# A change to a kernel

A Trainium2 kernel in raw Bass. Each change is traced through the code before it is run; then its result is given, and at the end why.

## The inputs

From the reference program:

~~~python
kernel_name = 'mk_audio_tower_d1_tok_aud1d768_r4_e3d906'
~~~

The reference program's inputs, by name, type and shape:

~~~text
x: float32 [64, 40000]
L0_tok_mel_filters: float32 [40, 51]
L0_tok_dct: float32 [13, 40]
L0_tok_w_proj: float32 [13, 192]
L0_tok_b_proj: float32 [192]
L0_attn_wq: float32 [192, 192]
L0_attn_bq: float32 [192]
L0_attn_wk: float32 [192, 192]
L0_attn_bk: float32 [192]
L0_attn_wv: float32 [192, 192]
L0_attn_bv: float32 [192]
L0_attn_wo: float32 [192, 192]
L0_ffn_b2: float32 [192]
L0_ffn_W1: int32 [768, 192]
L0_ffn_b1: int32 [768]
L0_ffn_W2: int32 [192, 768]
L0_ffn_gelu_lut: int32 [64]
~~~

## The kernel

This version passes the check below. Parts that the changes do not touch are left out, as marked.

~~~python
from contextlib import ExitStack
import numpy as np
import concourse.bass as bass
from concourse import mybir
F32 = mybir.dt.float32
BF16 = mybir.dt.bfloat16
I32 = mybir.dt.int32
ALU = mybir.AluOpType
ACT = mybir.ActivationFunctionType
AX = mybir.AxisListType.X
BATCH, AUDIO = 64, 40000
FRAME, HOP = 100, 160
FRAMES = 1 + (AUDIO - FRAME) // HOP
BINS = FRAME // 2 + 1
MELS, MFCC = 40, 13
D, HEADS, HD = 192, 12, 16
F = 768
CODES = 64
ROWS = 2
TB = FRAMES // 2
BLOCKS = 2 * ROWS
NT = BLOCKS * TB
STEPS = BATCH // ROWS
DC = D // 2
CH = HEADS // 2
TRIO = 3
GROUPS = HEADS // TRIO
SLOTS = ROWS * GROUPS
FC = F // 128
VW = 32
KEYS = 3 * TB
MASKED = -1e30
LN_EPS = 1e-5
S_IN, W1_S, W2_S, S_G_IN, S_G_OUT = 0.02, 0.01, 0.01, 0.05, 0.01
ZP_G_IN, ZP_G_OUT = -10, -120
ROUND = 12582912.0
NO_STEP = 1000.0
ACT_CHUNKS = (1, 3, 5)
def code_thresholds():
    scale = np.float32(S_IN * W1_S / S_G_IN)
    a = np.arange(-40000, 1, dtype=np.int64)
    code = np.rint(a.astype(np.float32) * scale).astype(np.int64) + ZP_G_IN + 128
    return np.array([a[np.argmax(code >= k)] for k in range(1, CODES)], np.float32)
def constants():
# ... lines 45 to 50 left out
    return {
# ... lines 52 to 56 left out
        "thresholds": np.tile(code_thresholds()[None], (128, 1)),
        "code_numbers": np.tile(np.arange(1, CODES, dtype=np.float32)[None], (128, 1)),
    }
def audio_tower(nc, a, out, steps=STEPS):
    with ExitStack() as ctx:
        def sb(name, shape, dt=F32):
            return ctx.enter_context(nc.sbuf_tensor(name, shape, dt))
        def psum(name, shape):
            return ctx.enter_context(nc.psum_tensor(name, shape, F32))
        def sem(name):
            return ctx.enter_context(nc.semaphore(name))
# ... lines 68 to 70 left out
        front_ps = psum("front_ps", [128, 512])
# ... lines 72 to 89 left out
        wq = sb("wq", [DC, 2, D])
        wk = sb("wk", [DC, 2, D])
# ... lines 92 to 124 left out
        hid = [sb(f"hid{p}", [TB, BLOCKS, D]) for p in range(2)]
# ... lines 126 to 155 left out
        codes_kept = nc.dram_tensor("codes_kept", (steps, DC, 2, NT), BF16, kind="Internal").ap()
# ... lines 157 to 174 left out
        hid_done = sem("hid_done")
        hid_ready = sem("hid_ready")
        stats1_ready = sem("stats1_ready")
# ... lines 178 to 180 left out
        x1_t_ready = sem("x1_t_ready")
        key_done = sem("key_done")
        key_ready = sem("key_ready")
        qry_done = sem("qry_done")
        qry_ready = sem("qry_ready")
# ... lines 186 to 191 left out
        probs_t_dve = sem("probs_t_dve")
        probs_t_act = sem("probs_t_act")
# ... lines 194 to 201 left out
        hid1_ready = sem("hid1_ready")
# ... lines 203 to 211 left out
        above_act = sem("above_act")
        ffn2_done = sem("ffn2_done")
        result_ready = sem("result_ready")
# ... lines 215 to 222 left out
        LOADS = 20
        HEIGHTS = 1 + 2 * (CODES - 1)
        def if_more_steps(eng, rest_pass, last_wait=None):
            more = eng.value_load(rest_steps[0:1, 0:1], min_val=0, max_val=1)
            with eng.If(more > 0):
                with eng.Fori(0, steps) as s:
                    rest_pass(s)
                if last_wait:
                    eng.wait_ge(*last_wait)
        block = ctx.enter_context(nc.Block())
        @block.sync
        def _(sp):
            def load_frames(s, p, n):
                sp.dma_start(frames[p][:], a["x"][bass.ds(s, 1), :, :, 0:FRAME].rearrange(
                    "s b p w -> p (s b) w")).then_inc(frames_in[p], 16)
            def bring(dst, src, done=weights_in):
                sp.dma_start(dst, src).then_inc(done, 16)
# ... lines 240 to 262 left out
            def store(s, p):
                sp.wait_ge(result_ready, 2 * s + 2)
                sp.dma_start(out[bass.ds(s, 1)].rearrange("s b p f -> p (s b) f"),
                             result[p][:]).then_inc(result_free[p], 16)
            def keep_codes(s):
                sp.dma_start(codes_kept[bass.ds(s, 1)].rearrange("s p c n -> p (s c) n"),
                             codes_t[:]).then_inc(kept_out, 16)
            def rest_pass(s):
                sp.wait_ge(kept_out, 16 * steps + 16 * s)
                sp.dma_start(codes_t[:], codes_kept[bass.ds(s, 1)].rearrange("s p c n -> p (s c) n")
                             ).then_inc(rest_in, 16)
                sp.dma_start(result[0][:], out[bass.ds(s, 1)].rearrange("s b p f -> p (s b) f")
                             ).then_inc(rest_in, 16)
                sp.wait_ge(rest_result, s + 1)
                sp.dma_start(out[bass.ds(s, 1)].rearrange("s b p f -> p (s b) f"),
                             result[0][:]).then_inc(kept_out, 16)
            def iteration(s, p, load=True, back=True):
                if load:
                    sp.wait_ge(frames_turned, s + 1)
                    load_frames(s + 2, p, 0)
                if back:
                    store(s - 1, 1 - p)
                    keep_codes(s - 1)
# ... lines 286 to 300 left out
        def _(pe):
            mm = nc.tensor.matmul
            pe.wait_ge(weights_in, 16 * (LOADS + 2))
            mm(front_ps[0:MELS, 0:D], dct[:], w_proj[:], start=True, stop=True).then_inc(setup_mm, 1)
            pe.wait_ge(weight_casts, 1)
            for j in range(FC):
# ... lines 307 to 314 left out
            def frames_turn(s, p, n):
                pe.wait_ge(frames_in[p], 16 * (n + 1))
                if not (isinstance(s, int) and s == 0):
                    pe.wait_ge(val_ready, 2 * s)
                for t in range(BLOCKS):
                    last = nc.tensor.transpose(front_ps[0:FRAME, t * TB:(t + 1) * TB],
                                               frames[p][:, t, :], ident[0:TB, 0:TB])
                last.then_inc(frames_turned, 1)
            def spectrum(s):
                pe.wait_ge(frames_t_ready, s + 1)
                mm(front_ps[0:2 * BINS, 0:NT], fourier[:], frames_t[:],
                   start=True, stop=True).then_inc(spectrum_done, 1)
            def mel(s):
                pe.wait_ge(power_ready, s + 1)
                mm(front_ps[0:MELS, 0:NT], mel_t[:], power[:],
                   start=True, stop=True).then_inc(mel_done, 1)
            def embed(s, half):
                pe.wait_ge(logmel_ready, s + 1)
                if half:
                    pe.wait_ge(hid_ready, 2 * s + 1)
                for t in range(2):
                    tb = 2 * half + t
                    last = mm(front_ps[0:TB, t * D:(t + 1) * D], logmel[:, tb * TB:(tb + 1) * TB],
                              mel_out[:], start=True, stop=True)
                last.then_inc(hid_done, 1)
            def x1_turn(s, c):
                pe.wait_ge(x1_ready, s + 1)
                if c:
                    pe.wait_ge(x1_t_ready, 2 * s + 1)
                for t in range(BLOCKS):
                    last = nc.tensor.transpose(front_ps[0:DC, t * TB:(t + 1) * TB],
                                               x1[:, t, c * DC:(c + 1) * DC], ident[0:TB, 0:TB])
                last.then_inc(x1_turned, 1)
            def project(s, m, w, before, count, done):
                pe.wait_ge(before, count)
                for c in range(2):
                    last = mm(front_ps[0:DC, 0:NT], w[:, c, m * DC:(m + 1) * DC], x1_t[:, c, :],
                              start=(c == 0), stop=(c == 1))
                last.then_inc(done, 1)
            def values(s, half):
                if half:
                    pe.wait_ge(val_ready, 2 * s + 1)
                else:
                    pe.wait_ge(qry_ready, 4 * s + 3)
                for t in range(2):
                    tb = 2 * half + t
                    for c in range(2):
                        last = mm(front_ps[0:TB, t * D:(t + 1) * D],
                                  x1_t[:, c, tb * TB:(tb + 1) * TB], wv[:, c, :],
                                  start=(c == 0), stop=(c == 1))
                last.then_inc(val_done, 1)
            def front_a(s, p, n, k):
                if k == 0:
                    frames_turn(s, p, n)
                elif k == 1:
                    mel(s)
                elif k == 2:
                    embed(s, 1)
                elif k == 4:
                    x1_turn(s, 1)
                elif k == 5:
                    project(s, 1, wk, key_ready, 2 * s + 1, key_done)
                elif k == 6:
                    project(s, 1, wq, qry_ready, 4 * s + 1, qry_done)
                elif k == 7:
                    values(s, 1)
            def front_b(s, p, n, k):
                if k == 0:
                    spectrum(s)
                elif k == 1:
                    embed(s, 0)
                elif k == 3:
                    x1_turn(s, 0)
                elif k == 4:
                    project(s, 0, wk, x1_t_ready, 2 * s + 2, key_done)
                elif k == 5:
                    project(s, 0, wq, key_ready, 2 * s + 2, qry_done)
                elif k == 6:
                    values(s, 0)
            def logits(s, p, k):
                b, g = k // GROUPS, k % GROUPS
                tok0, tok1 = 2 * b * TB, (2 * b + 1) * TB
                if k == 0:
                    pe.wait_ge(val_ready, 2 * s + 2)
                elif k == 2:
                    pe.wait_ge(qry_ready, 4 * s + 4)
                for t in range(TRIO):
                    if not (isinstance(s, int) and s == 0 and k == 0):
                        pe.wait_ge(exp_done, TRIO * (SLOTS * s + k - 1) + t + 1)
                    hd = TRIO * g + t
                    m = hd // CH
                    mm(logits_ps[0:TB, t, TB:KEYS], ident_b[0:TB, 0:TB], causal[:],
                       start=True, stop=False, skip_group_check=True)
                    mm(logits_ps[0:TB, t, 0:2 * TB], qry[p][:, hd, tok1:tok1 + TB],
                       key[p][:, m, tok0:tok0 + 2 * TB], start=False, stop=False,
                       skip_group_check=True)
                    mm(logits_ps[0:TB, t, 2 * TB:KEYS], qry[p][:, hd, tok0:tok0 + TB],
                       key[p][:, m, tok0:tok0 + TB], start=False, stop=True,
                       skip_group_check=True).then_inc(logits_done, 1)
            def probs_turn(s, k, t):
                n = SLOTS * s + k
                bank = (TRIO * k + t) % 2
                pe.wait_ge(exp_done, TRIO * n + t + 1)
                if t == 2:
                    pe.wait_ge(probs_t_dve, n + 1)
                elif not (isinstance(n, int) and n == 0):
                    pe.wait_ge(probs_t_act, 2 * n - 1 + t)
                for j, at in enumerate((1, 0, 2)):
                    last = nc.tensor.transpose(turned_ps[0:TB, bank, at * TB:(at + 1) * TB],
                                               probs[k % 2][:, t, j * TB:(j + 1) * TB],
                                               ident[0:TB, 0:TB])
                last.then_inc(probs_turned, 1)
            def mix(s, p, k):
                b, g = k // GROUPS, k % GROUPS
                n = SLOTS * s + k
                pe.wait_ge(probs_t_dve, n + 1)
                pe.wait_ge(probs_t_act, 2 * n + 2)
                if g % 2 == 0 and not (isinstance(n, int) and n == 0):
                    pe.wait_ge(mixed_raw_ready, 4 * s + k // 2)
                for t in range(TRIO):
                    hd = TRIO * g + t
                    p_t = probs_t[k % 2]
                    at = (g % 2) * 2 * TB
                    rows = slice(VW * t, VW * (t + 1))
                    mm(mixed_ps[rows, at:at + TB], val[p][:, 2 * b + 1, hd, :],
                       p_t[:, t, 0:TB], start=True, stop=False, skip_group_check=True)
                    last = mm(mixed_ps[rows, at:at + 2 * TB], val[p][:, 2 * b, hd, :],
                              p_t[:, t, TB:KEYS], start=False, stop=True, skip_group_check=True)
                if g % 2:
                    last.then_inc(mixed_done, 1)
            def turn_back(s, c2):
                pe.wait_ge(mixed_raw_ready, 4 * s + c2 + 1)
                if c2:
                    pe.wait_ge(mixed_ready, 4 * s + c2)
                later = not (isinstance(s, int) and s == 0)
                if c2 == 0 and later:
                    pe.wait_ge(hid1_ready, 2 * s)
                elif c2 == 1 and later:
                    pe.wait_ge(above_dve, 3 * s - 1)
                elif c2 == 2:
                    pe.wait_ge(hid1_ready, 2 * s + 1)
                    if later:
                        pe.wait_ge(result_ready, 2 * s - 1)
                elif c2 == 3 and later:
                    pe.wait_ge(result_ready, 2 * s)
                w = TRIO * VW
                for q in range(2):
                    for o in range(2):
                        last = nc.tensor.transpose(
                            back_ps[0:TB, (2 * q + o) * w:(2 * q + o + 1) * w],
                            mixed_raw[:, o, (1 - q) * TB:(2 - q) * TB], ident[0:w, 0:w])
                last.then_inc(mixed_back, 1)
            def mixed_turn(s, b):
                pe.wait_ge(mixed_ready, 4 * s + 2 * b + 2)
                if b == 0 and not (isinstance(s, int) and s == 0):
                    pe.wait_ge(above_dve, 3 * s)
                for c in range(2):
                    for q in range(2):
                        last = nc.tensor.transpose(
                            back_ps[0:DC, (2 * c + q) * TB:(2 * c + q + 1) * TB],
                            mixed[:, q, c * DC:(c + 1) * DC], ident[0:TB, 0:TB])
                last.then_inc(mixed_turned, 1)
            def attn_out(s, b):
                pe.wait_ge(mixed_t_ready, 2 * s + b + 1)
                for q in range(2):
                    for c in range(2):
                        last = mm(back_ps[0:TB, q * D:(q + 1) * D],
                                  mixed_t[:, c, q * TB:(q + 1) * TB], wo[:, c, :],
                                  start=(c == 0), stop=(c == 1))
                last.then_inc(attn_done, 1)
# ... lines 485 to 496 left out
            def ffn1(s, j, attend):
                if j == 0:
                    pe.wait_ge(codes_t_ready, s + 1)
                elif j % 2:
                    pe.wait_ge(above_dve, 3 * s + j // 2 + 1)
                else:
                    pe.wait_ge(above_act, 3 * s + j // 2)
                if attend and j == 3:
                    pe.wait_ge(mixed_ready, 4 * (s + 1) + 2)
                elif attend and j == 5:
                    pe.wait_ge(hid1_ready, 2 * (s + 1) + 1)
                for c in range(2):
                    last = mm(back_ps[:, 0:NT], w1[:, c, j * 128:(j + 1) * 128], codes_t[:, c, :],
                              start=(c == 0), stop=(c == 1))
                last.then_inc(ffn1_done, 1)
            def ffn2(s, half, attend):
                if half:
                    pe.wait_ge(result_ready, 2 * s + 1)
                    if attend:
                        pe.wait_ge(mixed_ready, 4 * (s + 1) + 3)
                else:
                    pe.wait_ge(above_dve, 3 * s + 3)
                    pe.wait_ge(above_act, 3 * s + 3)
                for t in range(2):
                    tb = 2 * half + t
                    for j in range(FC):
                        last = mm(back_ps[0:TB, t * D:(t + 1) * D],
                                  above[:, j, tb * TB:(tb + 1) * TB], w2[:, j, :],
                                  start=(j == 0), stop=(j == FC - 1))
                last.then_inc(ffn2_done, 1)
            def back_a(s, k, attend, back):
                if back:
                    if k == 1:
                        turn_back(s - 1, 3)
                    elif k == 2:
                        attn_out(s - 1, 1)
                    elif k == 4:
                        ffn1(s - 1, 0, attend)
                    elif k == 7:
                        ffn2(s - 1, 0, attend)
                if attend:
                    if k == 3:
                        turn_back(s, 0)
                    elif k == 5:
                        turn_back(s, 1)
                    elif k == 6:
                        mixed_turn(s, 0)
            def back_b(s, k, attend, back):
                if attend:
                    if k == 6:
                        attn_out(s, 0)
                    elif k == 7:
                        turn_back(s, 2)
                if back:
                    if k == 4:
                        ffn1(s - 1, 1, attend)
                    elif k == 5:
                        ffn1(s - 1, 3, attend)
            def back_c(s, k, attend, back):
                if back:
                    if k == 1:
                        mixed_turn(s - 1, 1)
                    elif k == 3:
                        codes_turn(s - 1, attend)
                    elif k == 4:
                        ffn1(s - 1, 2, attend)
                    elif k == 5:
                        ffn1(s - 1, 4, attend)
                    elif k == 6:
                        ffn1(s - 1, 5, attend)
                    elif k == 7:
                        ffn2(s - 1, 1, attend)
            def iteration(s, p, n, front=True, attend=True, back=True):
                for k in range(SLOTS):
                    ps, pk, pp = (s, k - 1, p) if k else (s - 1, SLOTS - 1, 1 - p)
                    lag = (attend and k > 0) or (back and k == 0)
                    if front and k != 4:
                        front_a(s + 1, 1 - p, n, k)
                    if lag:
                        probs_turn(ps, pk, 0)
                        probs_turn(ps, pk, 1)
                    if front and k == 4:
                        front_a(s + 1, 1 - p, n, k)
                    if attend:
                        logits(s, p, k)
                    if lag:
                        probs_turn(ps, pk, 2)
                    back_a(s, k, attend, back)
                    if front and k != 3:
                        front_b(s + 1, 1 - p, n, k)
                    back_b(s, k, attend, back)
                    if lag:
                        mix(ps, pp, pk)
                    back_c(s, k, attend, back)
                    if front and k == 3:
                        front_b(s + 1, 1 - p, n, k)
            iteration(-1, 1, 0, attend=False, back=False)
            iteration(0, 0, 0, back=False)
            with pe.Fori(0, (steps - 2) // 2) as i:
                iteration(2 * i + 1, 1, i + 1)
                iteration(2 * i + 2, 0, i + 1)
            iteration(steps - 1, 1, 0, front=False)
            iteration(steps, 0, 0, front=False, attend=False)
            def rest_pass(s):
                pe.wait_ge(rest_in, 32 * s + 32)
# ... lines 602 to 609 left out
                for tb in range(BLOCKS):
                    bank = (front_ps, back_ps)[tb // 2]
                    for j in range(FC):
                        last = mm(bank[0:TB, (tb % 2) * D:(tb % 2 + 1) * D],
                                  height[:, j, tb * TB:(tb + 1) * TB], w2_f[:, j, :],
                                  start=(j == 0), stop=(j == FC - 1))
                last.then_inc(rest_ffn2, 1)
            pe.wait_ge(result_ready, 2 * steps)
            if_more_steps(pe, rest_pass)
        @block.scalar
        def _(act):
            def power_of(s):
                act.wait_ge(spectrum_done, s + 1)
                nc.scalar.activation(power[:], front_ps[0:2 * BINS, 0:NT],
                                     ACT.Square).then_inc(power_ready, 1)
            def log_of(s):
                act.wait_ge(mel_done, s + 1)
                nc.scalar.activation(logmel[0:MELS, :], front_ps[0:MELS, 0:NT], ACT.Ln,
                                     bias=mel_eps[0:MELS, :]).then_inc(logmel_ready, 1)
            def exp_table(s):
                if not (isinstance(s, int) and s == 0):
                    act.wait_ge(exp_table_in, s)
                nc.scalar.activation(any_exp[:], mel_eps[0:1, :], ACT.Exp
                                     ).then_inc(exp_table_in, 1)
            def keep_hid(s, p, half):
                act.wait_ge(hid_done, 2 * s + half + 1)
                if not (isinstance(s, int) and s < 2):
                    act.wait_ge(hid1_ready, 2 * (s - 2) + half + 1)
                nc.scalar.copy(hid[p][:, 2 * half:2 * half + 2, :],
                               front_ps[0:TB, 0:2 * D].rearrange("p (t d) -> p t d", t=2)
                               ).then_inc(hid_ready, 1)
            def keep_key(s, p, m):
                act.wait_ge(key_done, 2 * s + m + 1)
                nc.scalar.activation(key[p][:, m, :], front_ps[0:DC, 0:NT], ACT.Identity,
                                     bias=bk[:, m:m + 1]).then_inc(key_ready, 1)
            def exponentials(s, k, t):
                n = SLOTS * s + k
                act.wait_ge(max_ready, TRIO * n + t + 1)
                if t == 0:
                    if not (isinstance(n, int) and n < 2):
                        act.wait_ge(probs_turned, TRIO * (n - 1))
                for q, (lo, hi) in enumerate(((2 * TB, KEYS), (0, 2 * TB))):
                    last = nc.scalar.activation(probs[k % 2][:, t, lo:hi], logits_ps[0:TB, t, lo:hi],
                                                ACT.Exp, bias=neg_max[k % 2][:, q, t:t + 1])
                last.then_inc(exp_done, 1)
            def probs_keep(s, k, t):
                act.wait_ge(probs_turned, TRIO * (SLOTS * s + k) + t + 1)
                nc.scalar.copy(probs_t[k % 2][:, t, :], turned_ps[0:TB, (TRIO * k + t) % 2, 0:KEYS]
                               ).then_inc(probs_t_act, 1)
            def raw_keep(s, c2):
                act.wait_ge(mixed_done, 4 * s + c2 + 1)
                if not (isinstance(s, int) and s == 0 and c2 == 0):
                    act.wait_ge(mixed_back, 4 * s + c2)
                nc.scalar.copy(mixed_raw[:].rearrange("p o n -> p (o n)"),
                               mixed_ps[0:TRIO * VW, 0:4 * TB]).then_inc(mixed_raw_ready, 1)
            def mixed_keep(s, b):
                act.wait_ge(mixed_turned, 2 * s + b + 1)
                nc.scalar.copy(mixed_t[:], back_ps[0:DC, 0:4 * TB].rearrange(
                    "p (c n) -> p c n", c=2)).then_inc(mixed_t_ready, 1)
            def signs(s, j):
                act.wait_ge(ffn1_done, FC * s + j + 1)
                nc.scalar.activation(above[:, j, :], back_ps[:, 0:NT], ACT.Sign,
                                     bias=sign_bias[:, j:j + 1]).then_inc(above_act, 1)
            def iteration(s, p, front=True, attend=True, back=True):
                for k in range(SLOTS):
                    ps, pk = (s, k - 1) if k else (s - 1, SLOTS - 1)
                    lag = (attend and k > 0) or (back and k == 0)
                    if front and k == 1:
                        log_of(s + 1)
                    elif front and k == 5:
                        keep_key(s + 1, 1 - p, 1)
                    if attend and k in (3, 5, 7):
                        raw_keep(s, k // 2 - 1)
                    if back and k == 1:
                        raw_keep(s - 1, 3)
                    if lag:
                        probs_keep(ps, pk, 1)
                        probs_keep(ps, pk, 2)
                    if front and k == 0:
                        power_of(s + 1)
                    if front and k == 1:
                        exp_table(s + 1)
                    if attend:
                        exponentials(s, k, 0)
                    if attend and k == 6:
                        mixed_keep(s, 0)
                    if attend:
                        exponentials(s, k, 1)
                    if front:
                        if k == 1:
                            keep_hid(s + 1, 1 - p, 0)
                        elif k == 2:
                            keep_hid(s + 1, 1 - p, 1)
                        elif k == 4:
                            keep_key(s + 1, 1 - p, 0)
                    if back and k == 4:
                        signs(s - 1, 1)
                    if back and k == 5:
                        signs(s - 1, 3)
                    if attend:
                        exponentials(s, k, 2)
                    if back and k == 1:
                        mixed_keep(s - 1, 1)
                    if back and k == 6:
                        signs(s - 1, 5)
            act.wait_ge(pool_setup, 1)
            act.wait_ge(base_ready, 1)
            iteration(-1, 1, attend=False, back=False)
            iteration(0, 0, back=False)
            with act.Fori(0, (steps - 2) // 2) as i:
                iteration(2 * i + 1, 1)
                iteration(2 * i + 2, 0)
            iteration(steps - 1, 1, front=False)
            iteration(steps, 0, front=False, attend=False)
        @block.gpsimd
        def _(pool):
# ... lines 726 to 736 left out
            def inverse_root(var, veps, rstd, chain, at):
                wide = [TB, veps.shape[1]]
                nc.gpsimd.tensor_tensor(veps, var, ln_eps[0:TB, :].to_broadcast(wide),
                                        ALU.add).then_inc(chain, 1)
                pool.wait_ge(chain, at + 1)
                nc.gpsimd.tensor_tensor(rstd, veps, minus_half[0:TB, :].to_broadcast(wide),
                                        ALU.pow).then_inc(chain, 1)
            def root_front(s):
                pool.wait_ge(stats1_ready, 2 * s + 2)
                inverse_root(norm1[:, :, 1], veps1[:], rstd1[:], rstd1_ready, 2 * s)
            def root_back(s, p, b):
# ... lines 748 to 755 left out
            def base_back(s, p, b):
                lo, hi = 2 * b, 2 * b + 2
                if b == 0 and not (isinstance(s, int) and s == 0):
                    pool.wait_ge(result_ready, 2 * s)
                nc.gpsimd.tensor_tensor(hid1_base[:, lo:hi, :], hid1[p][:, lo:hi, :],
                                        base_row[:].unsqueeze(1).to_broadcast([TB, 2, D]),
                                        ALU.add).then_inc(hid1_base_ready, 1)
            def iteration(s, p, front=True, attend=True, back=True):
                if back:
                    root_back(s - 1, 1 - p, 1)
                if front:
                    root_front(s + 1)
                if back:
                    base_back(s - 1, 1 - p, 1)
                if attend:
                    root_back(s, p, 0)
                    base_back(s, p, 0)
# ... lines 773 to 780 left out
        def _(dve):
            v = nc.vector
            chain = [0]
            def link(ins):
                chain[0] += 1
                ins.then_inc(dve_chain, 1)
                dve.wait_ge(dve_chain, chain[0])
# ... lines 788 to 797 left out
            for j in range(FC):
                last = v.tensor_scalar(w2[:, j, :], w2_f[:, j, :], 0.5 if j in ACT_CHUNKS else 1.0,
                                       None, ALU.mult)
            last.then_inc(weight_casts, 1)
            dve.wait_ge(setup_mm, 1)
            v.tensor_copy(mel_out[0:MELS, :], front_ps[0:MELS, 0:D])
            link(v.tensor_tensor(jump[:], lut[:, 1:CODES], lut[:, 0:CODES - 1], ALU.subtract))
            link(v.tensor_scalar(jumps[:], jump[:], 0.0, None, ALU.not_equal))
# ... lines 806 to 825 left out
            link(v.tensor_scalar(base_half[:], base_half[:], S_G_OUT * W2_S, None, ALU.mult))
            v.tensor_tensor(base_row[:], base_half[:], b2[:], ALU.add).then_inc(base_ready, 1)
            def frames_keep(s):
                dve.wait_ge(frames_turned, s + 1)
                v.tensor_scalar(frames_t[:], front_ps[0:FRAME, 0:NT], window[:], None,
                                ALU.mult).then_inc(frames_t_ready, 1)
            def stats_front(s, p):
                for half in range(2):
                    dve.wait_ge(hid_ready, 2 * s + half + 1)
                    for t in (2 * half, 2 * half + 1):
                        last = v.bn_stats(stats1[:, t, :], hid[p][:, t, :])
                last.then_inc(stats1_ready, 1)
            def moments_front(s):
                for t in range(BLOCKS):
                    last = v.bn_aggr(norm1[:, t, :], stats1[:, t, :])
                last.then_inc(stats1_ready, 1)
            def x1_norm(s, p):
                dve.wait_ge(rstd1_ready, 2 * s + 2)
                for t in range(BLOCKS):
                    last = v.tensor_scalar(x1[:, t, :], hid[p][:, t, :], norm1[:, t, 0:1],
                                           rstd1[:, t:t + 1], ALU.subtract, ALU.mult)
                last.then_inc(x1_ready, 1)
            def x1_keep(s, c):
                dve.wait_ge(x1_turned, 2 * s + c + 1)
                v.tensor_copy(x1_t[:, c, :], front_ps[0:DC, 0:NT]).then_inc(x1_t_ready, 1)
            def qry_keep(s, m):
                dve.wait_ge(qry_done, 2 * s + m + 1)
                v.tensor_scalar(qry_all[:, m, :], front_ps[0:DC, 0:NT], bq[:, m:m + 1], None,
                                ALU.add).then_inc(qry_ready, 1)
            def qry_split(s, p, m):
                dve.wait_ge(qry_ready, 4 * s + 2 * m + 1)
                for h in range(CH):
                    last = v.tensor_scalar(qry[p][:, m * CH + h, :], qry_all[:, m, :], own[:, h:h + 1],
                                           None, ALU.mult)
                last.then_inc(qry_ready, 1)
            def val_keep(s, p, half):
                dve.wait_ge(val_done, 2 * s + half + 1)
                for t in range(2):
                    last = v.tensor_tensor(
                        val[p][:, 2 * half + t, :, 0:HD],
                        front_ps[0:TB, t * D:(t + 1) * D].rearrange("p (h d) -> p h d", d=HD),
                        bv[:].rearrange("p (h d) -> p h d", d=HD), ALU.add)
                last.then_inc(val_ready, 1)
            def maxima(s, k):
                for t in range(TRIO):
                    dve.wait_ge(logits_done, TRIO * (SLOTS * s + k) + t + 1)
                    for q, (lo, hi) in enumerate(((2 * TB, KEYS), (0, 2 * TB))):
                        last = v.tensor_reduce(neg_max[k % 2][:, q, t:t + 1],
                                               logits_ps[0:TB, t, lo:hi], AX, ALU.max, negate=True)
                    last.then_inc(max_ready, 1)
            def probs_keep(s, k):
                dve.wait_ge(probs_turned, TRIO * (SLOTS * s + k) + 1)
                v.tensor_copy(probs_t[k % 2][:, 0, :], turned_ps[0:TB, (TRIO * k) % 2, 0:KEYS]
                              ).then_inc(probs_t_dve, 1)
            def divide(s, c2):
                m = c2 % 2
                dve.wait_ge(mixed_back, 4 * s + c2 + 1)
                both = back_ps[0:TB, 0:2 * CH * VW].rearrange("p (q h e) -> p q h e", q=2, e=VW)
                v.reciprocal(inv_sum[:], both[:, :, :, HD]).then_inc(sums_ready, 1)
                dve.wait_ge(sums_ready, 4 * s + c2 + 1)
                v.tensor_tensor(mixed[:, :, m * DC:(m + 1) * DC].rearrange("p q (h d) -> p q h d", d=HD),
                                both[:, :, :, 0:HD],
                                inv_sum[:].unsqueeze(3).to_broadcast([TB, 2, CH, HD]),
                                ALU.mult).then_inc(mixed_ready, 1)
            def attn_keep(s, p, b):
                lo, hi = 2 * b, 2 * b + 2
                dve.wait_ge(attn_done, 2 * s + b + 1)
                v.tensor_tensor(hid1[p][:, lo:hi, :], hid[p][:, lo:hi, :],
                                back_ps[0:TB, 0:2 * D].rearrange("p (t d) -> p t d", t=2),
                                ALU.add).then_inc(hid1_ready, 1)
                dve.wait_ge(hid1_ready, 2 * s + b + 1)
                for t in range(lo, hi):
                    last = v.bn_stats(stats2[:, t, :], hid1[p][:, t, :])
                last.then_inc(stats2_ready, 1)
            def moments_back(b):
                for t in range(2 * b, 2 * b + 2):
                    last = v.bn_aggr(norm2[:, t, :], stats2[:, t, :])
                last.then_inc(stats2_ready, 1)
            def codes_of(s, p, b):
                lo, hi = 2 * b, 2 * b + 2
                dve.wait_ge(rstd2_ready, 6 * s + 3 * b + 3)
                for t in range(lo, hi):
                    last = v.tensor_scalar(x2[:, t, :], hid1[p][:, t, :], norm2[:, t, 0:1],
                                           rstd2[:, t:t + 1], ALU.subtract, ALU.mult)
                last.then_inc(x2_ready, 1)
                dve.wait_ge(x2_ready, 2 * s + b + 1)
                v.tensor_scalar(codes_in[:, lo:hi, :], x2[:, lo:hi, :], ROUND, ROUND,
                                ALU.add, ALU.subtract).then_inc(codes_ready, 1)
            def codes_keep(s):
                dve.wait_ge(codes_turned, s + 1)
                if not (isinstance(s, int) and s == 0):
                    dve.wait_ge(kept_out, 16 * s)
                wide = back_ps[0:DC, :].bitcast(BF16)[:, 0:2 * BLOCKS * (TB + 1)]
                v.tensor_scalar(codes_t[:].rearrange("p c (t n) -> p (c t) n", n=TB),
                                wide.rearrange("p (t n) -> p t n", n=TB + 1)[:, :, 0:TB],
                                127.0, -128.0, ALU.min, ALU.max).then_inc(codes_t_ready, 1)
            def thresholds(s, j):
                dve.wait_ge(ffn1_done, FC * s + j + 1)
                v.tensor_scalar(above[:, j, :], back_ps[:, 0:NT], limit[:, j:j + 1], None,
                                ALU.is_ge).then_inc(above_dve, 1)
            def result_keep(s, p, n, half):
                lo, hi = 2 * half, 2 * half + 2
                dve.wait_ge(ffn2_done, 2 * s + half + 1)
                if half == 0:
                    dve.wait_ge(hid1_base_ready, 2 * s + 2)
                    dve.wait_ge(result_free[p], 16 * n + 16)
                v.scalar_tensor_tensor(result[p][:, lo:hi, :],
                                       back_ps[0:TB, 0:2 * D].rearrange("p (t d) -> p t d", t=2),
                                       tab[0:TB, 3:4], hid1_base[:, lo:hi, :],
                                       ALU.mult, ALU.add).then_inc(result_ready, 1)
            def iteration(s, p, n, front=True, attend=True, back=True):
                for k in range(SLOTS):
                    ps, pk = (s, k - 1) if k else (s - 1, SLOTS - 1)
                    lag = (attend and k > 0) or (back and k == 0)
                    if front:
                        if k == 0:
                            frames_keep(s + 1)
                        elif k == 6:
                            qry_keep(s + 1, 1)
                        elif k == 7:
                            val_keep(s + 1, 1 - p, 1)
                    if front and k == 3:
                        dve.wait_ge(stats1_ready, 2 * s + 3)
                    if attend and k == 7:
                        dve.wait_ge(stats2_ready, 4 * s + 1)
                    if lag:
                        probs_keep(ps, pk)
                    if front and k == 3:
                        moments_front(s + 1)
                    if attend and k == 7:
                        moments_back(0)
                    if front and k == 4:
                        x1_keep(s + 1, 1)
                    if attend:
                        maxima(s, k)
                    if back and k == 3:
                        codes_of(s - 1, 1 - p, 1)
                    if attend and k == 0:
                        qry_split(s, p, 1)
                    if back:
                        if k == 1:
                            divide(s - 1, 3)
                        elif k == 2:
                            attn_keep(s - 1, 1 - p, 1)
                            dve.wait_ge(stats2_ready, 4 * (s - 1) + 3)
                        elif k == 4:
                            thresholds(s - 1, 0)
                        elif k == 7:
                            result_keep(s - 1, 1 - p, n, 0)
                    if attend and k == 3:
                        divide(s, 0)
                    if front and k == 3:
                        x1_norm(s + 1, 1 - p)
                    if attend and k == 5:
                        divide(s, 1)
                    if front:
                        if k == 2:
                            stats_front(s + 1, 1 - p)
                        elif k == 5:
                            qry_keep(s + 1, 0)
                        elif k == 6:
                            val_keep(s + 1, 1 - p, 0)
                    if back and k == 2:
                        moments_back(1)
                    if attend and k == 6:
                        attn_keep(s, p, 0)
                    if attend and k == 7:
                        divide(s, 2)
                    if front and k == 5:
                        qry_split(s + 1, 1 - p, 0)
                    if back:
                        if k == 3:
                            codes_keep(s - 1)
                        elif k == 4:
                            thresholds(s - 1, 2)
                        elif k == 5:
                            thresholds(s - 1, 4)
                        elif k == 7:
                            result_keep(s - 1, 1 - p, n, 1)
                    if front and k == 3:
                        x1_keep(s + 1, 0)
                    if attend and k == 7:
                        codes_of(s, p, 0)
            iteration(-1, 1, 0, attend=False, back=False)
            iteration(0, 0, 0, back=False)
            with dve.Fori(0, (steps - 2) // 2) as i:
                iteration(2 * i + 1, 1, i)
                iteration(2 * i + 2, 0, i)
            iteration(steps - 1, 1, steps // 2 - 1, front=False)
            iteration(steps, 0, steps // 2 - 1, front=False, attend=False)
            def rest_pass(s):
                for j in range(FC):
# ... lines 1018 to 1030 left out
                dve.wait_ge(rest_ffn2, s + 1)
                for half, bank in enumerate((front_ps, back_ps)):
                    lo, hi = 2 * half, 2 * half + 2
                    last = v.scalar_tensor_tensor(
                        result[0][:, lo:hi, :], bank[0:TB, 0:2 * D].rearrange(
# ... lines 1036 to 1063 left out
def kernel(**inputs):
# ... lines 1065 to 1068 left out
    ins = {name: nc.dram_tensor(f"in_{name}", value.shape, mybir.dt.from_np(value.dtype),
                                kind="ExternalInput").ap() for name, value in arrays.items()}
    out = nc.dram_tensor("out", (STEPS, BLOCKS, TB, D), F32, kind="ExternalOutput").ap()
# ... lines 1072 to 1076 left out
~~~

## The check

Each version is built for the chip and then run in the instruction-level simulator with its race detector on. The run must end, and the outputs must be finite and agree with the reference within bounds. A version can fail by a data race, a semaphore race, a deadlock, NaN or inf, wrong values, a read of memory that it has not written, or a refusal by the build. The simulator fills memory that was never written with NaN and refuses most reads of bytes that still belong to an earlier tile.

## Change 1, to the kernel above

~~~diff
--- before.py
+++ after.py
@@ -355,7 +355,7 @@
                 if half:
                     pe.wait_ge(val_ready, 2 * s + 1)
                 else:
-                    pe.wait_ge(qry_ready, 4 * s + 3)
+                    pe.wait_ge(qry_ready, 4 * s + 2)
                 for t in range(2):
                     tb = 2 * half + t
                     for c in range(2):
@@ -371,6 +371,19 @@
                 elif k == 2:
                     embed(s, 1)
                 elif k == 4:
+                    x1_turn(s, 0)
+                elif k == 5:
+                    project(s, 0, wk, x1_t_ready, 2 * s + 2, key_done)
+                elif k == 6:
+                    project(s, 0, wq, key_ready, 2 * s + 2, qry_done)
+                elif k == 7:
+                    values(s, 0)
+            def front_b(s, k):
+                if k == 0:
+                    spectrum(s)
+                elif k == 1:
+                    embed(s, 0)
+                elif k == 4:
                     x1_turn(s, 1)
                 elif k == 5:
                     project(s, 1, wk, key_ready, 2 * s + 1, key_done)
@@ -378,19 +391,6 @@
                     project(s, 1, wq, qry_ready, 4 * s + 1, qry_done)
                 elif k == 7:
                     values(s, 1)
-            def front_b(s, p, n, k):
-                if k == 0:
-                    spectrum(s)
-                elif k == 1:
-                    embed(s, 0)
-                elif k == 3:
-                    x1_turn(s, 0)
-                elif k == 4:
-                    project(s, 0, wk, x1_t_ready, 2 * s + 2, key_done)
-                elif k == 5:
-                    project(s, 0, wq, key_ready, 2 * s + 2, qry_done)
-                elif k == 6:
-                    values(s, 0)
             def logits(s, p, k):
                 b, g = k // GROUPS, k % GROUPS
                 tok0, tok1 = 2 * b * TB, (2 * b + 1) * TB
@@ -427,8 +427,6 @@
             def mix(s, p, k):
                 b, g = k // GROUPS, k % GROUPS
                 n = SLOTS * s + k
-                pe.wait_ge(probs_t_dve, n + 1)
-                pe.wait_ge(probs_t_act, 2 * n + 2)
                 if g % 2 == 0 and not (isinstance(n, int) and n == 0):
                     pe.wait_ge(mixed_raw_ready, 4 * s + k // 2)
                 for t in range(TRIO):
@@ -436,6 +434,10 @@
                     p_t = probs_t[k % 2]
                     at = (g % 2) * 2 * TB
                     rows = slice(VW * t, VW * (t + 1))
+                    if t == 0:
+                        pe.wait_ge(probs_t_dve, n + 1)
+                    else:
+                        pe.wait_ge(probs_t_act, 2 * n + t)
                     mm(mixed_ps[rows, at:at + TB], val[p][:, 2 * b + 1, hd, :],
                        p_t[:, t, 0:TB], start=True, stop=False, skip_group_check=True)
                     last = mm(mixed_ps[rows, at:at + 2 * TB], val[p][:, 2 * b, hd, :],
@@ -454,7 +456,7 @@
                 elif c2 == 2:
                     pe.wait_ge(hid1_ready, 2 * s + 1)
                     if later:
-                        pe.wait_ge(result_ready, 2 * s - 1)
+                        pe.wait_ge(above_act, 3 * s)
                 elif c2 == 3 and later:
                     pe.wait_ge(result_ready, 2 * s)
                 w = TRIO * VW
@@ -512,9 +514,9 @@
             def ffn2(s, half, attend):
                 if half:
                     pe.wait_ge(result_ready, 2 * s + 1)
+                else:
                     if attend:
                         pe.wait_ge(mixed_ready, 4 * (s + 1) + 3)
-                else:
                     pe.wait_ge(above_dve, 3 * s + 3)
                     pe.wait_ge(above_act, 3 * s + 3)
                 for t in range(2):
@@ -535,9 +537,7 @@
                     elif k == 7:
                         ffn2(s - 1, 0, attend)
                 if attend:
-                    if k == 3:
-                        turn_back(s, 0)
-                    elif k == 5:
+                    if k == 5:
                         turn_back(s, 1)
                     elif k == 6:
                         mixed_turn(s, 0)
@@ -545,8 +545,6 @@
                 if attend:
                     if k == 6:
                         attn_out(s, 0)
-                    elif k == 7:
-                        turn_back(s, 2)
                 if back:
                     if k == 4:
                         ffn1(s - 1, 1, attend)
@@ -570,26 +568,26 @@
                 for k in range(SLOTS):
                     ps, pk, pp = (s, k - 1, p) if k else (s - 1, SLOTS - 1, 1 - p)
                     lag = (attend and k > 0) or (back and k == 0)
-                    if front and k != 4:
+                    if front:
                         front_a(s + 1, 1 - p, n, k)
                     if lag:
                         probs_turn(ps, pk, 0)
                         probs_turn(ps, pk, 1)
-                    if front and k == 4:
-                        front_a(s + 1, 1 - p, n, k)
                     if attend:
+                        if k == 3:
+                            turn_back(s, 0)
+                        elif k == 7:
+                            turn_back(s, 2)
                         logits(s, p, k)
                     if lag:
                         probs_turn(ps, pk, 2)
                     back_a(s, k, attend, back)
-                    if front and k != 3:
-                        front_b(s + 1, 1 - p, n, k)
+                    if front:
+                        front_b(s + 1, k)
                     back_b(s, k, attend, back)
                     if lag:
                         mix(ps, pp, pk)
                     back_c(s, k, attend, back)
-                    if front and k == 3:
-                        front_b(s + 1, 1 - p, n, k)
             iteration(-1, 1, 0, attend=False, back=False)
             iteration(0, 0, 0, back=False)
             with pe.Fori(0, (steps - 2) // 2) as i:
@@ -631,13 +629,6 @@
                     act.wait_ge(exp_table_in, s)
                 nc.scalar.activation(any_exp[:], mel_eps[0:1, :], ACT.Exp
                                      ).then_inc(exp_table_in, 1)
-            def keep_hid(s, p, half):
-                act.wait_ge(hid_done, 2 * s + half + 1)
-                if not (isinstance(s, int) and s < 2):
-                    act.wait_ge(hid1_ready, 2 * (s - 2) + half + 1)
-                nc.scalar.copy(hid[p][:, 2 * half:2 * half + 2, :],
-                               front_ps[0:TB, 0:2 * D].rearrange("p (t d) -> p t d", t=2)
-                               ).then_inc(hid_ready, 1)
             def keep_key(s, p, m):
                 act.wait_ge(key_done, 2 * s + m + 1)
                 nc.scalar.activation(key[p][:, m, :], front_ps[0:DC, 0:NT], ACT.Identity,
@@ -676,8 +667,9 @@
                     lag = (attend and k > 0) or (back and k == 0)
                     if front and k == 1:
                         log_of(s + 1)
+                        exp_table(s + 1)
                     elif front and k == 5:
-                        keep_key(s + 1, 1 - p, 1)
+                        keep_key(s + 1, 1 - p, 0)
                     if attend and k in (3, 5, 7):
                         raw_keep(s, k // 2 - 1)
                     if back and k == 1:
@@ -687,8 +679,6 @@
                         probs_keep(ps, pk, 2)
                     if front and k == 0:
                         power_of(s + 1)
-                    if front and k == 1:
-                        exp_table(s + 1)
                     if attend:
                         exponentials(s, k, 0)
                     if attend and k == 6:
@@ -696,12 +686,8 @@
                     if attend:
                         exponentials(s, k, 1)
                     if front:
-                        if k == 1:
-                            keep_hid(s + 1, 1 - p, 0)
-                        elif k == 2:
-                            keep_hid(s + 1, 1 - p, 1)
-                        elif k == 4:
-                            keep_key(s + 1, 1 - p, 0)
+                        if k == 5:
+                            keep_key(s + 1, 1 - p, 1)
                     if back and k == 4:
                         signs(s - 1, 1)
                     if back and k == 5:
@@ -829,6 +815,13 @@
                 dve.wait_ge(frames_turned, s + 1)
                 v.tensor_scalar(frames_t[:], front_ps[0:FRAME, 0:NT], window[:], None,
                                 ALU.mult).then_inc(frames_t_ready, 1)
+            def hid_keep(s, p, half):
+                dve.wait_ge(hid_done, 2 * s + half + 1)
+                if not (isinstance(s, int) and s < 2):
+                    dve.wait_ge(hid1_ready, 2 * (s - 2) + half + 1)
+                v.tensor_copy(hid[p][:, 2 * half:2 * half + 2, :],
+                              front_ps[0:TB, 0:2 * D].rearrange("p (t d) -> p t d", t=2)
+                              ).then_inc(hid_ready, 1)
             def stats_front(s, p):
                 for half in range(2):
                     dve.wait_ge(hid_ready, 2 * s + half + 1)
@@ -853,7 +846,7 @@
                 v.tensor_scalar(qry_all[:, m, :], front_ps[0:DC, 0:NT], bq[:, m:m + 1], None,
                                 ALU.add).then_inc(qry_ready, 1)
             def qry_split(s, p, m):
-                dve.wait_ge(qry_ready, 4 * s + 2 * m + 1)
+                dve.wait_ge(qry_ready, 4 * s + 2 + m)
                 for h in range(CH):
                     last = v.tensor_scalar(qry[p][:, m * CH + h, :], qry_all[:, m, :], own[:, h:h + 1],
                                            None, ALU.mult)
@@ -940,23 +933,26 @@
                     if front:
                         if k == 0:
                             frames_keep(s + 1)
+                        elif k == 3:
+                            dve.wait_ge(stats1_ready, 2 * s + 3)
+                        elif k == 4:
+                            x1_keep(s + 1, 0)
                         elif k == 6:
-                            qry_keep(s + 1, 1)
+                            qry_keep(s + 1, 0)
                         elif k == 7:
-                            val_keep(s + 1, 1 - p, 1)
-                    if front and k == 3:
-                        dve.wait_ge(stats1_ready, 2 * s + 3)
+                            val_keep(s + 1, 1 - p, 0)
                     if attend and k == 7:
                         dve.wait_ge(stats2_ready, 4 * s + 1)
                     if lag:
                         probs_keep(ps, pk)
                     if front and k == 3:
                         moments_front(s + 1)
-                    if attend and k == 7:
-                        moments_back(0)
-                    if front and k == 4:
-                        x1_keep(s + 1, 1)
                     if attend:
+                        if k == 3:
+                            divide(s, 0)
+                        elif k == 7:
+                            divide(s, 2)
+                            moments_back(0)
                         maxima(s, k)
                     if back and k == 3:
                         codes_of(s - 1, 1 - p, 1)
@@ -972,26 +968,27 @@
                             thresholds(s - 1, 0)
                         elif k == 7:
                             result_keep(s - 1, 1 - p, n, 0)
-                    if attend and k == 3:
-                        divide(s, 0)
-                    if front and k == 3:
-                        x1_norm(s + 1, 1 - p)
                     if attend and k == 5:
                         divide(s, 1)
                     if front:
-                        if k == 2:
+                        if k == 1:
+                            hid_keep(s + 1, 1 - p, 0)
+                        elif k == 2:
+                            hid_keep(s + 1, 1 - p, 1)
                             stats_front(s + 1, 1 - p)
-                        elif k == 5:
-                            qry_keep(s + 1, 0)
+                        elif k == 3:
+                            x1_norm(s + 1, 1 - p)
+                        elif k == 4:
+                            x1_keep(s + 1, 1)
                         elif k == 6:
-                            val_keep(s + 1, 1 - p, 0)
+                            qry_keep(s + 1, 1)
+                        elif k == 7:
+                            val_keep(s + 1, 1 - p, 1)
                     if back and k == 2:
                         moments_back(1)
                     if attend and k == 6:
                         attn_keep(s, p, 0)
-                    if attend and k == 7:
-                        divide(s, 2)
-                    if front and k == 5:
+                    if front and k == 6:
                         qry_split(s + 1, 1 - p, 0)
                     if back:
                         if k == 3:
@@ -1002,8 +999,6 @@
                             thresholds(s - 1, 4)
                         elif k == 7:
                             result_keep(s - 1, 1 - p, n, 1)
-                    if front and k == 3:
-                        x1_keep(s + 1, 0)
                     if attend and k == 7:
                         codes_of(s, p, 0)
             iteration(-1, 1, 0, attend=False, back=False)
~~~

### Trace

1. Diff in order.
 - `values`, half 0: waits `qry_ready` 4s+2, was 4s+3.
 - `front_a`/`front_b` exchange the halves of `x1_turn`, `project` and `values`; bank `front_ps`.
 - `mix`: its two waits move into the `t` loop; `probs_t_dve`, `probs_t_act`, `mixed_ps`.
 - `turn_back`, c2 = 2: `above_act` 3s replaces `result_ready` 2s-1; bank `back_ps`.
 - `ffn2`: the `mixed_ready` wait moves from half 1 to half 0.
 - PE iteration: `turn_back` 0 and 2 go before `logits`; the `front_*` exceptions at k = 3 and 4 vanish.
 - Scalar: `keep_hid` removed, `exp_table` earlier, both `keep_key` calls at k = 5.
 - Vector: `hid_keep` added; `qry_split` waits 4s+2+m; x1, qry and val keeps, `divide` 0 and 2, and `moments_back(0)` move.

2. Who counts `qry_ready`? Only the vector queue: `qry_keep(0)` and `qry_keep(1)` at k = 6, `qry_split(0)` later in k = 6, `qry_split(1)` at k = 0 of the next iteration. For step 0 the values are 1, 2, 3, 4; for step 5 they are 21 to 24. `project(s,1,wq)` waits 4s+1 = keep 0. `values(s,0)` waits 4s+2 = keep 1, the last reader of `front_ps`. `qry_split` m=0 waits 4s+2, which covers keep 0; m=1 waits 4s+3, after keep 1. `logits` at k = 2 waits 4s+4. The new numbers match the new order.

3. `front_ps` is one bank with many users; is every write behind the previous read?
 - `frames_turn`: `val_ready` 2s; `spectrum`: `frames_t_ready`; `mel`: `power_ready`; `embed(0)`: `logmel_ready`; `embed(1)`: `hid_ready` 2s+1.
 - `x1_turn(0)`: `x1_ready`, incremented by `x1_norm`, downstream of `stats_front`, which waits `hid_ready` 2s+2.
 - `x1_turn(1)`: `x1_t_ready` 2s+1; wk half 0: 2s+2; wk half 1: `key_ready` 2s+1; wq half 0: 2s+2; wq half 1: `qry_ready` 4s+1; values half 0: 4s+2; half 1: `val_ready` 2s+1.
 Each names the direct predecessor in the new PE order, so PE never shares the bank with a reader.

4. Removed `keep_hid` carried waits on `hid_done` and `hid1_ready`. Did another scalar instruction lean on them? `log_of` overwrites `logmel`, read by the previous step's embeds: it waits `mel_done`, and the Trainium skill's tensor engine page has MATMULs complete in program order, with mel after those embeds. `power_of` waits `spectrum_done`, after the previous mel. `keep_key` writes `key[1-p]`, read by `logits(s-1)`, and waits `key_done` from a later matmul. Nothing was lost there.

5. `hid_keep(s+1,1-p,half)` on vector: the operands are a fp32 PSUM read and an SBUF write, legal by the PSUM access table. It waits `hid1_ready` 2(s-1)+half+1. For half 1 at k = 2 that is 2s, given by `attn_keep(s-1,1-p,1)`, which stands above it in the same k = 2. Half 0 needs 2s-1, from k = 6 of the previous iteration. Arguments 0 and 1 are skipped as ints. The readers of `hid` wait: `stats_front` tests `hid_ready`, so the same-engine hazard the vector page warns of is covered.

6. Can k = 1..2 lock? PE k=1: mel, turns, logits, `turn_back(s-1,3)`, `embed(0)`. Vector k=1: `probs_keep`, maxima, `divide(s-1,3)`, `hid_keep(0)`. Scalar supplies log, then `raw_keep(s-1,3)`. PE k=2 opens with `embed(1)`, needing only `hid_keep(0)`. The chain goes forward.

7. k = 3: PE puts `turn_back(s,0)` before `logits`; vector puts `divide(s,0)` before maxima. `turn_back` needs `mixed_raw_ready` 4s+1: scalar `raw_keep(s,0)`, first at its k = 3, fed by the k = 2 mix (pk = 1). It also needs `hid1_ready` 2s, from vector k = 2. Scalar then waits for `probs_turn(2,2)`, which follows logits(3); logits needs only the exponentials of k = 2. No circle. `codes_of` and `x1_norm` depend on Pool roots fed by `moments_back(1)` and `moments_front`, both earlier.

8. k = 4: `x1_turn(0)` leads PE and waits for `x1_norm` from vector k = 3, whose tail `codes_keep` needs `codes_turn` at the end of PE k = 3. Its body is left out; its place did not move. Vector then needs `ffn1(0)` for `thresholds(0)`, then `x1_turn(1)`; PE issues them in that order, and `ffn1(1)`, which needs thresholds 0, comes after. `signs(1)` then frees `ffn1(2)`.

9. k = 5: scalar takes `keep_key(0)` first, from PE's first matmul. Its `keep_key(1)` stands before `signs(3)` and `exponentials(5,2)`. PE reaches wk half 1 after logits(5), `probs_turn(4,2)` and `turn_back(s,1)`; these need the exponentials of k = 4, vector `probs_keep(4)`, `raw_keep(s,1)` and `above_dve` 3s-1. None is behind `keep_key(1)`. `ffn1(3)`, feeding `signs(3)`, follows wk half 1 on PE.

10. k = 6: vector opens with `qry_keep(0)`, fed by wq half 0, which waits `key_ready` 2s+2 in the step's own count. After maxima it waits `qry_keep(1)`: PE's wq half 1 follows `mixed_turn(s,0)`, needing `above_dve` 3s from k = 5. Then `attn_out`, and `attn_keep` follows. The orders agree.

11. `turn_back(s,2)` at k = 7 now follows `ffn1(s-1,5)` in `back_ps`. Its reader is `signs(s-1,5)`, the third `above_act` of that step: 3(s-1)+3 = 3s. For s = 1 that is 3. `attn_keep(s,0)` is covered by `hid1_ready` 2s+1. Its source needs `mixed_raw_ready` 4s+3, from scalar's first act at k = 7.
 Next, `ffn2(s-1,0)` overwrites the bank and waits `mixed_ready` 4s+3 = `divide(s,2)`, now before maxima(7). `ffn2` half 1 waits `result_ready` 2(s-1)+1, and `turn_back(s,3)` in the next iteration waits 2s, meaning both results of s-1. At s = 0 no result exists, and `mixed_ready` 3 protects it.

12. Does `divide(s,2)` overwrite `mixed` before `mixed_turn(s,0)` read it? It waits `mixed_back` from a transpose after `mixed_turn` on PE; ordered. `moments_back(0)` stays behind the `stats2_ready` 4s+1 wait. Pool's `root_back(s,p,0)` then feeds `codes_of(s,p,0)` at the end of k = 7; `base_back(s,p,0)` stands later on Pool, so no circle arises there. That body is left out and unchanged.

13. `mix` counts: after step n, the scalar has done 2n+1 at t=1 and 2n+2 at t=2. The loop waits `probs_t_dve` n+1 for t = 0, then 2n+1, then 2n+2: exactly the slices read.

14. Logits(s,0) needs `qry_split(s,0)`. It waits `val_ready` 2s+2, incremented at k = 7 by an instruction behind the split on the FIFO vector queue, whose DRAIN the skill describes as emptying the pipe before the next op. `val_keep(0)` at k = 7 writes `val[1-p]`, last read by mix(s-1,7) at k = 0.

15. Ends: iteration -1 has only front, with both keys at k = 5 and the waits on literal counts met. Iteration steps-1 has no front; iteration steps has no attend, so `ffn2` skips `mixed_ready`. `front_b(s+1, k)` matches its new signature.

16. No fault found. The riskiest access is `turn_back(s,2)` writing `back_ps` before `ffn2`, closed by `pe.wait_ge(above_act, 3 * s)`; the renumbered `qry_ready` comes next and its counts agree. The forecast is a pass, with residual doubt in the unprinted lines.

Verdict before the run: it passes the check (chance of passing: 88 in 100).

### Result

The version passed the check.

## Why change 1 passed

A near version deadlocked:

~~~text
DeadlockException: Deadlock detected!
simulate(): machine quiescent with 15 timeline(s) still parked — deadlock:
  Core 0: DVE waits for an instruction of its own.
  The program has branches, so an instruction said to be still to come may never run.
  Core 0: DVE is stuck at I-3849 (TensorCopy, kernel.py:822): hid1_ready (Sem143) is 1 and must be >= 2. DVE I-3872 (TensorTensor, kernel.py:886) would add 1, but comes 11 instructions after this wait, on the same engine; 6 more instructions would add to it.
  Core 0: ACT is stuck at I-2733 (TensorCopy, kernel.py:648): probs_turned (Sem132) is 29 and must be >= 30. PE I-636 (Matmult, kernel.py:423) adds 1
~~~

From that version to this one:

~~~diff
--- before.py
+++ after.py
@@ -934,6 +934,4 @@
                         if k == 0:
                             frames_keep(s + 1)
-                        elif k == 2:
-                            hid_keep(s + 1, 1 - p, 1)
                         elif k == 3:
                             dve.wait_ge(stats1_ready, 2 * s + 3)
@@ -977,4 +975,5 @@
                             hid_keep(s + 1, 1 - p, 0)
                         elif k == 2:
+                            hid_keep(s + 1, 1 - p, 1)
                             stats_front(s + 1, 1 - p)
                         elif k == 3:
~~~

The move of the `hid` copy from the scalar queue to the vector queue could most easily have broken. `hid_keep(s + 1, 1 - p, 1)` waits `hid1_ready` for 2(s-1)+2 = 2s. That count comes from `attn_keep(s - 1, 1 - p, 1)`, which sits on the same vector queue, also at k = 2. The Trainium skill's PSUM page calls VectorE's queue strict FIFO, so the wait must stand behind its own increment. Here it does: `attn_keep` is in the earlier `if back:` block, `hid_keep` in the later `if front:` block.

The near version put `hid_keep` in the first block of k = 2. With s = 1 it needs 2*(2-2)+1+1 = 2 and finds 1. The message shows exactly that: `hid1_ready` "is 1 and must be >= 2", and the `TensorTensor` that would add 1 "comes 11 instructions after this wait, on the same engine".

The scalar line follows. 30 is `probs_keep` with n = 9, t = 2. Likely PE is parked in `probs_turn` at `probs_t_dve` 10, which the stuck vector queue has yet to add; the message does not name that wait.

In the kernel before the change the same wait stood on the scalar queue, in `keep_hid`, where the vector queue could still reach `attn_keep`.

On a chip. No chip run of this version is shown, and a pass in the simulator leaves that open.

The trace in hindsight. The forecast was right. Step 5 decided it: it derives 2s and places `attn_keep(s-1,1-p,1)` "above it in the same k = 2", the exact order the near version broke. Step 6 is false in "needing only `hid_keep(0)`": `embed(s, 1)` also waits `logmel_ready` s + 1, already met by `embed(s, 0)`. Step 14 rests on a partial citation: the Vector engine page says the DRAIN is "not a data-visibility fence", so the DRAIN does not by itself order `qry_split` before `logits`. Step 16 names `turn_back(s,2)` as riskiest, while the near failure lay in `hid_keep`. Steps 7, 8 and 12 lean on the left-out `root_back` and `codes_turn`; the run shows they raise no fault in the simulator.

To carry over. When work with its waits moves from one engine's in-order queue to another, check whether the increment each wait needs is now on that same queue, and that it stands before the wait in every iteration.
